# A change to a kernel

A Trainium2 kernel in Tile for eight cores. Each change is traced through the code before it is run; then its result is given, and at the end why.

## The inputs

From the reference program:

~~~python
kernel_name = 'mk_seq_preln_d2_jaxref_r8_9adbea'
~~~

The reference program's inputs, by name, type and shape, before any split over the cores:

~~~text
L0_attn_x: bfloat16 [8, 256, 128]
L0_attn_w_qkv: bfloat16 [384, 128]
L0_attn_w_out: bfloat16 [128, 128]
L0_ffn_w_gate_w: bfloat16 [128, 8]
L0_ffn_w_gate_b: bfloat16 [8]
L0_ffn_W1: bfloat16 [8, 128, 32]
L0_ffn_b1: bfloat16 [8, 32]
L0_ffn_W2: bfloat16 [8, 32, 128]
L0_ffn_b2: bfloat16 [8, 128]
L1_attn_w_kv_down: bfloat16 [128, 128]
L1_attn_w_kv_up: bfloat16 [128, 2048]
L1_attn_w_q: bfloat16 [128, 1024]
L1_attn_w_out: bfloat16 [1024, 128]
L1_ffn_w_in: bfloat16 [512, 128]
L1_ffn_w_out: bfloat16 [128, 256]
L1_ffn_w1: bfloat16 [512, 128]
L1_ffn_w2: bfloat16 [8, 128, 256]
L1_ffn_wg: bfloat16 [2, 128]
L1_ffn_we: bfloat16 [8, 128]
L1_ffn_gb: bfloat16 [2]
L1_ffn_eb: bfloat16 [8]
~~~

## The kernel

This version passes the check below.

~~~python
import ml_dtypes
import numpy as np
import concourse.bass as bass
import concourse.tile as tile
from concourse import bass_isa, mybir
F32 = mybir.dt.float32
BF16 = mybir.dt.bfloat16
I32 = mybir.dt.int32
ALU = mybir.AluOpType
ACT = mybir.ActivationFunctionType
AX = mybir.AxisListType
GROUPS = [list(range(8))]
NEG = -30000.0
def input_shard_spec():
    return {"L0_attn_x": (("core_a", "core_b", "hbm"), None, None)}
def _consts():
    p = np.arange(128)
    ident = np.eye(128)
    keep = (p[:, None] <= p[None, :]).astype(np.float64)
    neg = np.where(p[:, None] <= p[None, :], 0.0, -1e30)
    s = np.arange(256)
    w = np.where(s[:, None] > s[None, :], 1.0, 0.0) + np.where(s[:, None] == s[None, :], -512.0, 0.0)
    w0, w1 = w[0::2], w[1::2]
    bd = np.zeros((128, 16, 9))
    for h in range(16):
        bd[h * 8 : h * 8 + 8, h, :] = 1.0
    jm = np.zeros((128, 4))
    jm[p, (p // 8) % 4] = 1.0
    sel = np.zeros((128, 16))
    sel[p[:48], p[:48] % 16] = 1.0
    negkq = np.where(p[:, None] <= p[None, :], 0.0, NEG)
    parts = [ident, np.eye(128) - 1.0 / 128, jm, bd.reshape(128, 144), keep, neg, w0, w1, negkq, sel]
    names = ["ident", "cen", "jm", "bd", "keep", "neg", "w0", "w1", "negkq", "sel"]
    offs, o = {}, 0
    for n, a in zip(names, parts):
        offs[n] = (o, a.shape[1])
        o += a.shape[1]
    return np.concatenate(parts, 1).astype(ml_dtypes.bfloat16), offs
def bc(ap, axis, n):
    a = ap.unsqueeze(axis)
    shape = list(a.shape)
    shape[axis] = n
    return a.broadcast_to(shape)
def kernel(tc: tile.TileContext, ins: dict, outs: list) -> None:
    nc = tc.nc
    out = outs[0]
    cdata, offs = _consts()
    V, S, P, T = nc.vector, nc.scalar, nc.gpsimd, nc.tensor
    with (
        tc.sbuf_pool(name="cst", bufs=1) as cst,
        tc.sbuf_pool(name="act", bufs=1) as sb,
        tc.sbuf_pool(name="work", bufs=2) as wk,
        tc.psum_pool(name="ps", bufs=5) as psp,
        tc.psum_pool(name="px", bufs=1) as pxp,
        tc.psum_pool(name="pt", bufs=2) as ptp,
    ):
        def ps(shape, name, dtype=F32):
            return psp.tile(shape, dtype, name=name, tag="ps")
        def psx(shape, name, dtype=F32):
            return pxp.tile(shape, dtype, name=name, tag="px")
        def pst(shape, name, dtype=F32):
            return ptp.tile(shape, dtype, name=name, tag="pt")
        def mm(o, l, r, start=True, stop=True):
            return T.matmul(o, l, r, start=start, stop=stop, skip_group_check=True)
        def load(eng, name, shape, src):
            t = cst.tile(shape, BF16, name=name)
            eng.dma_start(out=t[:], in_=src)
            return t
        wz = cst.tile([128, 256], BF16, name="wz")
        V.memset(wz[:], 1.0)
        wps = []
        def warm(n):
            for _ in range(n):
                mm(wps[-1], wz[:, 0:128], wz[:])
        blk = lambda a: a.rearrange("(i p) d -> p i d", p=128)
        xb = load(nc.sync, "xb", [128, 2, 128], ins["L0_attn_x"][0, :, :].rearrange("(p i) d -> p i d", i=2))
        cc_dram = nc.inline_tensor(cdata, name="kconsts")
        cb = cst.tile([128, cdata.shape[1]], BF16, name="cb")
        c1 = offs["keep"][0]
        nc.scalar.dma_start(out=cb[:, 0:c1], in_=cc_dram[:, 0:c1])
        wqkv = load(nc.sync, "wqkv", [128, 3, 128], blk(ins["L0_attn_w_qkv"][:, :]))
        nc.scalar.dma_start(out=cb[:, c1:], in_=cc_dram[:, c1:])
        wo0 = load(nc.sync, "wo0", [128, 128], ins["L0_attn_w_out"][:, :])
        wdn = load(nc.sync, "wdn", [128, 128], ins["L1_attn_w_kv_down"][:, :])
        wq = load(nc.sync, "wq", [128, 1024], ins["L1_attn_w_q"][:, :])
        wup = load(nc.sync, "wup", [128, 2048], ins["L1_attn_w_kv_up"][:, :])
        wg0 = load(nc.gpsimd, "wg0", [128, 8], ins["L0_ffn_w_gate_w"][:, :])
        gb0 = load(nc.gpsimd, "gb0", [128, 8], ins["L0_ffn_w_gate_b"][:].unsqueeze(0).broadcast_to([128, 8]))
        w1e = load(nc.gpsimd, "w1e", [128, 8, 32], ins["L0_ffn_W1"][:, :, :].rearrange("e d h -> d e h"))
        w2e = load(nc.gpsimd, "w2e", [128, 2, 128], blk(ins["L0_ffn_W2"][:, :, :].flatten_outer_dims()))
        b1b = load(nc.gpsimd, "b1b", [128, 2], ins["L0_ffn_b1"][:, :].flatten().rearrange("(j p) -> p j", p=128))
        b2e = load(nc.gpsimd, "b2e", [8, 128], ins["L0_ffn_b2"][:, :])
        wo1 = load(nc.sync, "wo1", [128, 8, 128], blk(ins["L1_attn_w_out"][:, :]))
        win = cst.tile([128, 8, 128], BF16, name="win")
        nc.sync.dma_start(out=win[:, 0:4], in_=blk(ins["L1_ffn_w_in"][:, :]))
        nc.sync.dma_start(out=win[:, 4:8], in_=blk(ins["L1_ffn_w1"][:, :]))
        wof = load(nc.sync, "wof", [128, 256], ins["L1_ffn_w_out"][:, :])
        w2f = load(nc.sync, "w2f", [128, 8, 256], ins["L1_ffn_w2"][:, :, :].rearrange("e d h -> d e h"))
        wge = cst.tile([10, 128], BF16, name="wge")
        nc.gpsimd.dma_start(out=wge[0:2], in_=ins["L1_ffn_wg"][:, :])
        nc.gpsimd.dma_start(out=wge[2:10], in_=ins["L1_ffn_we"][:, :])
        b10 = cst.tile([128, 10], BF16, name="b10")
        nc.gpsimd.dma_start(out=b10[:, 0:2], in_=ins["L1_ffn_gb"][:].unsqueeze(0).broadcast_to([128, 2]))
        nc.gpsimd.dma_start(out=b10[:, 2:10], in_=ins["L1_ffn_eb"][:].unsqueeze(0).broadcast_to([128, 8]))
        def c(name):
            o, n = offs[name]
            return cb[:, o : o + n]
        ident = c("ident")
        RSQRT, EXP = "abs_reciprocal_sqrt_and_small", "exp_and_others"
        S.preload_act_table_set(RSQRT)
        eps = cst.tile([128, 1], F32, name="eps")
        V.memset(eps[:], 1e-5)
        ENG = {mybir.EngineType.PE, mybir.EngineType.DVE, mybir.EngineType.Activation, mybir.EngineType.Pool}
        ones = cst.tile([128, 1], BF16, name="ones")
        V.memset(ones[:], 1.0)
        ones32 = cst.tile([128, 1], F32, name="ones32")
        V.memset(ones32[:], 1.0)
        ident32 = cst.tile([128, 128], F32, name="ident32")
        jm = cst.tile([128, 4], F32, name="jm")
        def transposes(dst, srcs, eng, nrow=128):
            n = len(srcs)
            pt = pst([128, 8, 128], "ptr", BF16)
            for i, s_ in enumerate(srcs):
                T.transpose(pt[:, i, 0:nrow], s_, ident[0:nrow, 0:nrow])
            if eng is S:
                S.copy(dst, pt[:, 0:n, 0:nrow])
            else:
                eng.tensor_copy(dst, pt[:, 0:n, 0:nrow])
        def ln_tiles(nm):
            return [sb.tile([128, 2, k], F32, name=n + nm) for n, k in (("st", 6), ("mv", 2), ("rs", 1))]
        def ln_stats(xf, tiles):
            st, mv, rs = tiles
            for i in (0, 1):
                V.bn_stats(st[:, i, :], xf[i])
            for i in range(2):
                V.bn_aggr(mv[:, i, :], st[:, i, :])
            S.activation(rs[:], mv[:, :, 1:2], ACT.Abs_reciprocal_sqrt, bias=eps[:])
        def residual(x, xp, tiles):
            st, mv, rs = tiles
            for i in range(2):
                V.bn_stats(st[:, i, :], xp[i])
                S.copy(x[:, i, :], xp[i])
            for i in range(2):
                V.bn_aggr(mv[:, i, :], st[:, i, :])
            S.activation(rs[:], mv[:, :, 1:2], ACT.Abs_reciprocal_sqrt, bias=eps[:])
        def ln_xn(xf, tiles, between=None):
            st, mv, rs = tiles
            xn = wk.tile([128, 2, 128], BF16, name="xn")
            for i in range(2):
                V.tensor_scalar(xn[:, i, :], xf[:, i, :], mv[:, i, 0:1], rs[:, i], ALU.subtract, ALU.mult)
                if between and i == 0:
                    between()
            return xn
        def ln_T(xn, nm, split=True):
            xnT = sb.tile([128, 256], BF16, name="xnT_" + nm)
            xnTv = xnT[:].rearrange("d (p i) -> d i p", i=2)
            pts = [ps([128, 128], "ptx", BF16) for i in range(2)]
            for i in range(2):
                T.transpose(pts[i][:], xn[:, i, :], ident)
            for i in range(2):
                if split is None or (i == 1 and split):
                    S.copy(xnTv[:, i, :], pts[i][:])
                else:
                    V.tensor_copy(xnTv[:, i, :], pts[i][:])
            return xnT
        def raw_logits(xf, x32, lp, w32, W):
            xp = ps([128, 2, 128], "xTp")
            for i in range(2):
                T.transpose(xp[:, i, :], xf[:, i, :], ident32[:])
            S.copy(x32[:], xp[:])
            warm(W)
            for i in range(2):
                mm(lp[:, i, :], x32[:, i, :], w32, i == 0)
        P.tensor_copy(ident32[:], ident)
        b1f = cst.tile([128, 2], F32, name="b1f")
        va = sb.tile([128, 2, 16, 65], BF16, name="va")
        P.memset(va[:, :, :, 64:65], 1.0)
        v1 = sb.tile([128, 2, 16, 9], BF16, name="v1")
        P.memset(v1[:, :, :, 8:9], 1.0)
        wqkvT = cst.tile([128, 3, 128], BF16, name="wqkvT")
        wdo = cst.tile([128, 2, 128], BF16, name="wdo")
        wdT, wo0T = wdo[:, 0], wdo[:, 1]
        wqT = cst.tile([128, 8, 128], BF16, name="wqT")
        wdkT = cst.tile([128, 8, 128], BF16, name="wdkT")
        am = cst.tile([128, 8, 2, 128], BF16, name="am")
        winT = cst.tile([128, 8, 128], BF16, name="winT")
        wofT = cst.tile([128, 2, 128], BF16, name="wofT")
        w2T = cst.tile([128, 2, 8, 128], BF16, name="w2T")
        wgeT = cst.tile([128, 10], BF16, name="wgeT")
        wgec = cst.tile([128, 11], F32, name="wgec")
        b11 = cst.tile([128, 11], F32, name="b11")
        wp_w2 = []
        x2h = sb.tile([128, 2, 2, 128], BF16, name="x2h")
        def split_hi_lo(h, x):
            P.tensor_copy(h[:, 0], x[:])
            P.tensor_tensor(h[:, 1], x[:], h[:, 0], ALU.subtract)
        latT = cst.tile([128, 256], BF16, name="latT")
        wgc = cst.tile([128, 8], F32, name="wgc")
        with tc.manual_schedule(engines=ENG):
            V.tensor_copy(jm[:], c("jm"))
            wps.append(psx([128, 256], "warm")[:])
            warm(13)
            wq_pt = pst([128, 3, 128], "ptr3", BF16)
            for i in range(3):
                T.transpose(wq_pt[:, i, :], wqkv[:, i, :], ident)
            warm(3)
            lna = ln_tiles("a0")
            ln_stats([xb[:, 0, :], xb[:, 1, :]], lna)
            S.preload_act_table_set(EXP)
            V.tensor_copy(wqkvT[:], wq_pt[:, 0:3, :])
            xn = ln_xn(xb, lna)
            xnT = ln_T(xn, "a0")
            warm(3)
            qk_ps = ps([128, 2, 256], "qkps")
            for j in (1, 0):
                mm(qk_ps[:, j, :], wqkvT[:, j, :], xnT[:])
            kv_ps = ps([128, 2, 2, 128], "kvps")
            for i in range(2):
                mm(kv_ps[:, i], xnT[:, i * 128 : i * 128 + 128], wqkvT[:, 1:3, :])
            phiT = sb.tile([128, 2, 256], BF16, name="phiT")
            qx = sb.tile([128, 4, 256], BF16, name="qx")
            eqk = sb.tile([128, 2, 256], BF16, name="eqk")
            rq = sb.tile([128, 256], F32, name="rq")
            phik = sb.tile([128, 128], BF16, name="phik")
            ekk = sb.tile([128, 128], BF16, name="ekk")
            S.activation(eqk[:, 1, :], qk_ps[:, 1, :], ACT.Exp)
            S.activation(rq[:], qk_ps[:, 0, :], ACT.Relu, scale=-1.0)
            S.activation(eqk[:, 0, :], rq[:], ACT.Exp, scale=-1.0)
            S.activation(rq[:, 0:128], kv_ps[:, 0, 0, :], ACT.Relu, scale=-1.0)
            S.activation(ekk[:], rq[:, 0:128], ACT.Exp, scale=-1.0)
            V.tensor_scalar(eqk[:, 1, :], eqk[:, 1, :], 1.0, None, ALU.min)
            for j in (1, 0):
                V.scalar_tensor_tensor(phiT[:, j, :], qk_ps[:, j, :], 0.0, eqk[:, j, :], ALU.max, ALU.add)
            pt_wd = pst([128, 2, 128], "ptw", BF16)
            T.transpose(pt_wd[:, 0, :], wdn[:], ident)
            T.transpose(pt_wd[:, 1, :], wo0[:], ident)
            pt_wq = pst([128, 8, 128], "ptq", BF16)
            for j in range(8):
                T.transpose(pt_wq[:, j, :], wq[:, 128 * j : 128 * j + 128], ident)
            for j in range(4):
                if j == 3:
                    S.activation(qx[:, j, :], phiT[:, 0, :], ACT.Copy, scale=jm[:, j : j + 1])
                else:
                    V.tensor_scalar(qx[:, j, :], phiT[:, 0, :], jm[:, j : j + 1], None, ALU.mult)
            V.scalar_tensor_tensor(phik[:], kv_ps[:, 0, 0, :], 0.0, ekk[:], ALU.max, ALU.add)
            S.copy(wdo[:], pt_wd[:])
            S.copy(v1[:, :, :, 0:8], kv_ps[:, :, 1, :].rearrange("p i (h e) -> p i h e", e=8))
            at0 = sb.tile([128, 2, 16, 128], BF16, name="at0")
            keep = c("keep")
            def wdk(j, alloc=pst):
                wp = alloc([128, 4, 128], "wdkps")
                for u in range(4):
                    mm(wp[:, u, :], wup[:, 128 * (4 * j + u) : 128 * (4 * j + u) + 128], wdT)
                return wp
            def score(i, g):
                sp = ps([128, 4, 128], "scps")
                r = slice(32 * g, 32 * g + 32)
                mm(sp[:], phiT[r, 1, i * 128 : i * 128 + 128], qx[r, :, i * 128 : i * 128 + 128])
                return sp
            def masked(i, g, sp, how):
                dst = at0[:, i, 4 * g : 4 * g + 4, :]
                if how == "V":
                    V.tensor_tensor(dst, sp[:], bc(keep, 1, 4), ALU.mult)
                elif how == "M":
                    mm(sp[:], ident, bc(c("neg"), 1, 4), False, True)
                    S.activation(dst, sp[:], ACT.Relu)
                else:
                    S.copy(dst, sp[:])
                    P.affine_select(dst, dst, pattern=[[0, 4], [1, 128]], compare_op=ALU.is_ge, fill=0.0, base=0, channel_multiplier=-1)
            warm(5)
            u01, u00, u03, u02, u11 = score(0, 1), score(0, 0), score(0, 3), score(0, 2), score(1, 1)
            masked(0, 1, u01, "P")
            masked(0, 0, u00, "V")
            masked(0, 3, u03, "P")
            masked(0, 2, u02, "V")
            masked(1, 1, u11, "P")
            u13, u10 = score(1, 3), score(1, 0)
            masked(1, 3, u13, "M")
            u12 = score(1, 2)
            masked(1, 0, u10, "V")
            masked(1, 2, u12, "V")
            P.tensor_copy(b1f[:], b1b[:])
            P.tensor_copy(b11[:, 0:10], b10[:])
            P.tensor_tensor(b11[:, 10:11], b11[:, 1:2], b11[:, 0:1], ALU.subtract)
            s_ps = ps([128, 144], "sps")
            mm(s_ps[:], phik[:], v1[:, 0].rearrange("p h e -> p (h e)"))
            sbd = sb.tile([128, 144], BF16, name="sbd")
            V.tensor_tensor(sbd[:], s_ps[:], c("bd"), ALU.mult)
            oT = sb.tile([128, 256], BF16, name="oT")
            den = sb.tile([128, 2, 16], F32, name="den")
            o0 = sb.tile([128, 2, 16, 8], BF16, name="o0")
            def numer(i):
                nps = ps([128, 16, 9], "nps")
                for k, g in enumerate((0, 1, 2, 3) if i == 0 else (1, 3, 0, 2)):
                    for h in range(4 * g, 4 * g + 4):
                        mm(nps[:, h, :], at0[:, i, h, :], v1[:, i, h, :], k == 0 and h == 4 * g, i == 0)
                if i == 1:
                    mm(nps[:].rearrange("p h e -> p (h e)"), phiT[:, 0, 128:256], sbd[:], False, True)
                return nps
            def norm(i, nps):
                V.tensor_scalar(den[:, i], nps[:, :, 8], 1e-6, None, ALU.max)
                V.reciprocal(den[:, i], den[:, i])
                V.tensor_tensor(o0[:, i], nps[:, :, 0:8], bc(den[:, i], 2, 8), ALU.mult)
                pt = ps([128, 128], "pto", BF16)
                T.transpose(pt[:], o0[:, i].rearrange("p h e -> p (h e)"), ident)
                return pt
            def amul(par, j):
                wp = pst([128, 4, 128], "amps")
                b = 64 * par
                for u in range(4):
                    mm(wp[:, u, :], wqT[b : b + 64, 4 * j + u, :], wdkT[b : b + 64, 4 * j + u, :])
                return am[:, 4 * j : 4 * j + 4, par, :], wp[:]
            def am_copy(prod, lo=0, hi=4, eng=S):
                dst, wp = prod
                if eng is S:
                    S.activation(dst[:, lo:hi], wp[:, lo:hi], ACT.Copy, scale=0.125)
                else:
                    V.tensor_scalar(dst[:, lo:hi], wp[:, lo:hi], 0.125, None, ALU.mult)
            n0 = numer(0)
            wpk = [wdk(0)]
            S.copy(wdkT[:, 0:4, :], wpk[0][:])
            n1 = numer(1)
            gp = ps([128, 8], "gp")
            mm(gp[:], c("cen"), wg0[:])
            S.copy(wqT[:], pt_wq[:])
            S.copy(wgc[:], gp[:])
            S.preload_act_table_set(RSQRT)
            warm(2)
            wpk.append(wdk(1, ps))
            pt0 = norm(0, n0)
            pt1 = norm(1, n1)
            V.tensor_copy(oT[:, 0:128], pt0[:])
            V.tensor_copy(wdkT[:, 4:6, :], wpk[1][:, 0:2])
            V.tensor_copy(oT[:, 128:256], pt1[:])
            V.tensor_copy(wdkT[:, 6:8, :], wpk[1][:, 2:4])
            x1p = [ps([128, 128], "op0") for i in range(2)]
            for i in range(2):
                mm(x1p[i][:], ident, xb[:, i, :], True, False)
            for i in range(2):
                mm(x1p[i][:], oT[:, i::2], wo0T, False, True)
            x1 = sb.tile([128, 2, 128], F32, name="x1")
            lnb = ln_tiles("f0")
            residual(x1, [t[:] for t in x1p], lnb)
            S.preload_act_table_set("gelu_and_others")
            x32 = sb.tile([128, 2, 128], F32, name="x32_f0")
            warm(4)
            xTp = ps([128, 2, 128], "xTp")
            for i in range(2):
                T.transpose(xTp[:, i, :], x1[:, i, :], ident32[:])
            am00 = amul(0, 0)
            am10 = amul(1, 0)
            x1h = sb.tile([128, 2, 2, 128], BF16, name="x1h")
            split_hi_lo(x1h, x1)
            xn = ln_xn(x1, lnb, lambda: V.tensor_copy(x32[:], xTp[:]))
            am_copy(am00, 0, 2, V)
            warm(1)
            lp = ps([128, 2, 8], "lgp")
            for i in range(2):
                mm(lp[:, i, :], x32[:, i, :], wgc[:], i == 0)
            xnT = ln_T(xn, "f0", None)
            vv = ps([128, 2, 256], "vv")
            v8 = ps([8, 256], "v8")
            x2t = [ps([128, 136], "f0ps") for i in range(2)]
            x2p = [t[:, 0:128] for t in x2t]
            cnt_ps = x2t[0][0:1, 128:136]
            def expert_ident():
                for i in range(2):
                    for k in range(2):
                        mm(x2p[i], ident, x1h[:, k, i, :], k == 0, False)
            expert_ident()
            pt_win = psx([128, 8, 128], "ptwin", BF16)
            for j in range(8):
                T.transpose(pt_win[:, j, :], win[:, j, :], ident)
            h_ps = ps([128, 2, 256], "hps")
            wps.append(h_ps[:, 0, :])
            for j in range(2):
                mm(h_ps[:, j, :], w1e[:, 4 * j : 4 * j + 4, :].rearrange("p e h -> p (e h)"), xnT[:])
            am_copy(am00, 2, 4)
            rs = lnb[2]
            lg = sb.tile([128, 2, 8], F32, name="lg")
            top = sb.tile([128, 2, 8], F32, name="top")
            un = sb.tile([128, 2, 8], BF16, name="un")
            for i in range(2):
                V.scalar_tensor_tensor(lg[:, i, :], lp[:, i, :], rs[:, i], gb0[:], ALU.mult, ALU.add)
            for i in range(2):
                V.max(top[:, i, :], lg[:, i, :])
            unx = sb.tile([128, 2, 8, 32], BF16, name="unx")
            for i in (1, 0):
                V.tensor_scalar(un[:, i, :], lg[:, i, :], top[:, i, 1:2], None, ALU.is_lt)
                (P if i else V).tensor_copy(unx[:, i], bc(un[:, i], 2, 32))
            lga = sb.tile([128, 9, 16], F32, name="lga")
            with tc.collective(replica_groups=GROUPS, shared_outs=[lga[:, 0:8, :]], sems=1) as cc:
                (recv,) = cc.sems
                inc = cc.remote_dma_broadcast_einops(lga[:, 0:8, :], lg[:].rearrange("p a b -> p (a b)"), remote_sem=recv, repeat="R p f -> S p R f")
                cc.wait_inc(recv, inc, acquire=[lga[:, 0:8, :]])
            hg = sb.tile([128, 2, 256], BF16, name="hg")
            hm = sb.tile([128, 2, 256], BF16, name="hm")
            sel8 = sb.tile([8, 256], BF16, name="sel8")
            flag = sb.tile([1, 1], F32, name="flag")
            few = sb.tile([1, 8], F32, name="few")
            x2 = sb.tile([128, 2, 128], F32, name="x2")
            lnc = ln_tiles("a1")
            def selection():
                for j in range(2):
                    for i in range(2):
                        mm(vv[:, j, :], unx[:, i, 4 * j : 4 * j + 4, :].rearrange("p e h -> p (e h)"), c("w%d" % i), j == 0 and i == 0, i == 1)
            def expert_selected():
                for i in range(2):
                    mm(v8[:], un[:, i, :], c("w%d" % i), i == 0, i == 1)
                V.tensor_scalar(sel8[:], v8[:], -384.0, None, ALU.is_ge)
            def expert_mask():
                for j in range(2):
                    V.scalar_tensor_tensor(hm[:, j, :], vv[:, j, :], -384.0, hg[:, j, :], ALU.is_ge, ALU.mult)
            def expert_out():
                for i in range(2):
                    mm(x2p[i], sel8[:, i::2], b2e[:], False, False)
                for i in range(2):
                    mm(x2p[i], hm[:, 0, i::2], w2e[:, 0, :], False, False)
                for i in range(2):
                    mm(x2p[i], hm[:, 1, i::2], w2e[:, 1, :], False, True)
            for j in range(2):
                S.activation(hg[:, j, :], h_ps[:, j, :], ACT.Gelu, bias=b1f[:, j : j + 1])
            S.preload_act_table_set(RSQRT)
            for i in range(2):
                mm(cnt_ps, ones[:], un[:, i, :], False, i == 1)
            V.tensor_scalar(few[:], cnt_ps, 128.0, None, ALU.is_lt, ALU.add, accum_out=flag[:])
            expert_selected()
            selection()
            am01 = amul(0, 1)
            am_copy(am10)
            expert_mask()
            V.tensor_copy(winT[:], pt_win[:])
            rv = nc.values_load(flag[0:1, 0:1].bitcast(I32), min_val=0, max_val=2**31 - 1)
            expert_out()
            with tc.If(rv > 0):
                S.preload_act_table_set(EXP)
                V.tensor_copy(lga[:, 8, :], lg[:].rearrange("p i e -> p (i e)"))
                la = lga[:].rearrange("p r (i e) -> p (r i) e", e=8)
                tpa = sb.tile([128, 18, 8], F32, name="tpa")
                gz = sb.tile([128, 18, 8], F32, name="gz")
                gs = sb.tile([128, 18], F32, name="gs")
                gm = sb.tile([128, 18, 8], F32, name="gm")
                for k in range(18):
                    V.max(tpa[:, k, :], la[:, k, :])
                V.tensor_tensor(gz[:], la, tpa[:, :, 0:1].broadcast_to([128, 18, 8]), ALU.subtract)
                S.activation(gz[:], gz[:], ACT.Exp)
                V.tensor_tensor(gm[:], la, tpa[:, :, 1:2].broadcast_to([128, 18, 8]), ALU.is_ge)
                V.tensor_reduce(gs[:], gz[:], AX.X, ALU.add)
                V.reciprocal(gs[:], gs[:])
                V.tensor_tensor(gm[:], gm[:], gz[:], ALU.mult)
                V.tensor_tensor(gm[:], gm[:], bc(gs[:], 2, 8), ALU.mult)
                dsum = sb.tile([128, 16], F32, name="dsum")
                V.tensor_reduce(dsum[:], gm[:, 0:16, :].rearrange("p (r i) e -> p (i e) r", i=2), AX.X, ALU.add)
                V.tensor_scalar(dsum[:], dsum[:], 1e-6, None, ALU.add)
                V.reciprocal(dsum[:], dsum[:])
                route = sb.tile([128, 16], F32, name="route")
                V.scalar_tensor_tensor(route[:], gm[:, 16:18, :].rearrange("p i e -> p (i e)"), 8.0, dsum[:], ALU.mult, ALU.mult)
                parts = sb.tile([128, 3, 16], BF16, name="parts")
                rest = sb.tile([128, 2, 16], F32, name="rest")
                V.tensor_copy(parts[:, 0, :], route[:])
                V.tensor_tensor(rest[:, 0, :], route[:], parts[:, 0, :], ALU.subtract)
                V.tensor_copy(parts[:, 1, :], rest[:, 0, :])
                V.tensor_tensor(rest[:, 1, :], rest[:, 0, :], parts[:, 1, :], ALU.subtract)
                V.tensor_copy(parts[:, 2, :], rest[:, 1, :])
                rt_ps = h_ps[0:48, 0, 0:64].bitcast(BF16)
                T.transpose(rt_ps, parts[:].rearrange("p k c -> p (k c)"), ident)
                rT = sb.tile([48, 128], BF16, name="rT")
                V.tensor_copy(rT[:], rt_ps)
                junk = [[sb.tile([128, 256], BF16, name="junk%d%d" % (k, i)) for i in range(2)] for k in range(2)]
                rank = [sb.tile([128, 2, 4], F32, name="rank%d" % k) for k in range(2)]
                for k in range(4):
                    rb = (h_ps, vv)[k % 2]
                    es_ = (2 * (k // 2) + 4 * (k % 2), 2 * (k // 2) + 4 * (k % 2) + 1)
                    for q, e_ in enumerate(es_):
                        for i in range(2):
                            hot = c("sel")[0:48, 8 * i + e_ : 8 * i + e_ + 1].broadcast_to([48, 128])
                            mm(rb[:, q, 128 * i : 128 * i + 128], hot, rT[:], q == 0 and i == 0, True)
                    for q, e_ in enumerate(es_):
                        for i in range(2):
                            r1 = route[:, 8 * i + e_ : 8 * i + e_ + 1]
                            acc = rank[k % 2][:, i, e_ % 4 : e_ % 4 + 1]
                            if k % 2 == 0:
                                V.tensor_scalar(junk[0][i][:], rb[:, q, :], r1, None, ALU.is_gt, ALU.add, accum_out=acc)
                            else:
                                S.activation(junk[1][i][:], rb[:, q, :], ACT.Sign, bias=r1, scale=-1.0, accum_out=acc)
                V.scalar_tensor_tensor(un[:, :, 0:4], rank[0][:], 127.5, un[:, :, 0:4], ALU.is_gt, ALU.max)
                V.scalar_tensor_tensor(un[:, :, 4:8], rank[1][:], -0.5, un[:, :, 4:8], ALU.is_lt, ALU.max)
                V.tensor_copy(unx[:], bc(un[:], 3, 32))
                expert_ident()
                selection()
                expert_selected()
                expert_mask()
                expert_out()
                S.preload_act_table_set(RSQRT)
            warm(3)
            am11 = amul(1, 1)
            residual(x2, x2p, lnc)
            am_copy(am11, 0, 2, V)
            warm(2)
            S.preload_act_table_set(EXP)
            am_copy(am01)
            warm(4)
            xn = ln_xn(x2, lnc)
            xnT = ln_T(xn, "a1", False)
            am_copy(am11, 2, 4, V)
            warm(3)
            split_hi_lo(x2h, x2)
        def w2_T(j, eng, alloc):
            pt = alloc([128, 8, 128], "ptw2", BF16)
            for e_ in range(8):
                T.transpose(pt[:, e_, :], w2f[:, e_, 128 * j : 128 * j + 128], ident)
            if eng:
                eng.copy(w2T[:, j], pt[:])
            return pt
        gT = sb.tile([128, 16, 256], BF16, name="gT")
        e0 = sb.tile([128, 16, 256], BF16, name="e0")
        e1 = sb.tile([128, 16, 128], BF16, name="e1")
        gmm = []
        def gproj(h2, eng):
            gp_ = ps([128, 2, 256], "gps")
            for u in range(2):
                last = mm(gp_[:, u, :], am[:, h2, u, :], xnT[:])
            gmm.append(last.ins)
            if eng is S:
                S.copy(gT[:, 2 * h2 : 2 * h2 + 2, :], gp_[:])
            else:
                V.tensor_copy(gT[:, 2 * h2 : 2 * h2 + 2, :], gp_[:])
        def causal(a):
            P.affine_select(a, a, pattern=[[0, a.shape[1]], [1, 128]], compare_op=ALU.is_ge, fill=0.0, base=0, channel_multiplier=-1)
        def sc0(h2, masked=False):
            p0 = ps([128, 2, 256], "t0")
            mm(p0[:], xnT[:, 0:128], gT[:, 2 * h2 : 2 * h2 + 2, :], True, not masked)
            if masked:
                mm(p0[:, :, 0:128], ident, bc(c("neg"), 1, 2), False, True)
            S.activation(e0[:, 2 * h2 : 2 * h2 + 2, :], p0[:], ACT.Exp)
            if not masked:
                causal(e0[:, 2 * h2 : 2 * h2 + 2, 0:128])
        exps = []
        def sc1(h4, masked=False):
            p1 = psx([128, 4, 128], "t1")
            mm(p1[:], xnT[:, 128:256], gT[:, 4 * h4 : 4 * h4 + 4, 128:256], True, not masked)
            if masked:
                mm(p1[:], ident, bc(c("neg"), 1, 4), False, True)
            exps.append(S.activation(e1[:, 4 * h4 : 4 * h4 + 4, :], p1[:], ACT.Exp).ins)
            if not masked:
                causal(e1[:, 4 * h4 : 4 * h4 + 4, :])
        def vproj(i, u):
            pv = ps([128, 8, 64], "pv")
            mm(pv[:].rearrange("p h d -> p (h d)"), latT[:, 128 * i : 128 * i + 128], wup[:, 1024 + 512 * u : 1536 + 512 * u])
            S.copy(va[:, i, 8 * u : 8 * u + 8, 0:64], pv[:])
        yb = sb.tile([128, 2, 16, 64], BF16, name="yb")
        yT = sb.tile([128, 8, 256], BF16, name="yT")
        rden = sb.tile([128, 2, 16], F32, name="rden")
        def pv_mm(i, h4, alloc=ps):
            yp = alloc([128, 4, 65], "yp")
            for u in range(4):
                h = 4 * h4 + u
                mm(yp[:, u, :], e0[:, h, 128 * i : 128 * i + 128], va[:, 0, h, :], u == 0, i == 0)
                if i == 1:
                    mm(yp[:, u, :], e1[:, h, :], va[:, 1, h, :], False, True)
            return yp
        def pv_den(i, h4, yp):
            V.reciprocal(rden[:, i, 4 * h4 : 4 * h4 + 4], yp[:, :, 64])
        def pv_norm(i, h4, yp):
            V.tensor_tensor(yb[:, i, 4 * h4 : 4 * h4 + 4, :], yp[:, :, 0:64], bc(rden[:, i, 4 * h4 : 4 * h4 + 4], 2, 64), ALU.mult)
        def pv_(i, h4, alloc=ps, between=None):
            yp = pv_mm(i, h4, alloc)
            pv_den(i, h4, yp)
            if between:
                between()
            pv_norm(i, h4, yp)
        def ytrans(i, w, eng, alloc=pst):
            pt = alloc([128, 4, 128], "pty", BF16)
            for j in range(4):
                T.transpose(pt[:, j, :], yb[:, i, 8 * w + 2 * j : 8 * w + 2 * j + 2, :].rearrange("p h d -> p (h d)"), ident)
            dst = yT[:, 4 * w : 4 * w + 4, 128 * i : 128 * i + 128]
            (S.copy if eng is S else V.tensor_copy)(dst, pt[:, 0:4])
        x3p = [None, None]
        def ident_x2():
            for i in range(2):
                for k in range(2):
                    mm(x3p[i][:], ident, x2h[:, k, i, :], k == 0, False)
        def outproj1():
            for j in range(4):
                for i in range(2):
                    mm(x3p[i][:], yT[:, j, i::2], wo1[:, j, :], False, False)
        with tc.manual_schedule(engines=ENG):
            gp_ = [ps([128, 256], "gps") for u in range(2)]
            for u in range(2):
                mm(gp_[u][:], am[:, 0, u, :], xnT[:])
            V.tensor_copy(gT[:, 0, :], gp_[0][:])
            S.copy(gT[:, 1, :], gp_[1][:])
            lat = pst([128, 256], "lat")
            mm(lat[:], wdn[:], xnT[:])
            S.copy(latT[:], lat[:])
            gproj(1, V)
            sc0(0)
            vproj(0, 0)
            gproj(2, V)
            sc0(1)
            sc1(0)
            pt_wge = pst([128, 10], "ptwge", BF16)
            T.transpose(pt_wge[:], wge[:], ident[0:10, 0:10])
            V.tensor_copy(wgeT[:], pt_wge[:])
            gproj(3, V)
            vproj(1, 0)
            gp = pst([128, 10], "gp1")
            mm(gp[:], c("cen"), wgeT[:])
            V.tensor_copy(wgec[:, 0:10], gp[:])
            V.tensor_tensor(wgec[:, 10:11], wgec[:, 1:2], wgec[:, 0:1], ALU.subtract)
            sc0(2)
            pv_(0, 0, ps, lambda: gproj(4, V))
            sc0(3)
            sc1(1)
            pv_(1, 0, ps, lambda: gproj(5, V))
            vproj(0, 1)
            sc0(4)
            pv_(0, 1, ps, lambda: gproj(6, V))
            sc0(5)
            sc1(2)
            pv_(1, 1, ps, lambda: gproj(7, V))
            vproj(1, 1)
            sc0(6)
            pv_(0, 2, ps, lambda: ytrans(0, 0, V))
            sc0(7, True)
            sc1(3, True)
            y12 = pv_mm(1, 2)
            y03 = pv_mm(0, 3)
            pv_den(1, 2, y12)
            pv_den(0, 3, y03)
            pv_norm(1, 2, y12)
            ytrans(1, 0, S)
            S.preload_act_table_set(RSQRT)
            y13 = pv_mm(1, 3)
            pv_norm(0, 3, y03)
            pv_den(1, 3, y13)
            x3p[0] = ps([128, 128], "op1")
            x3p[1] = ps([128, 128], "op1")
            ident_x2()
            w2_T(0, S, psx)
            okd = sb.tile([128, 2, 16], F32, name="okd")
            oks = sb.tile([128, 1], F32, name="oks")
            flag2 = sb.tile([1, 1], I32, name="flag2")
            V.tensor_scalar(okd[:], rden[:], 1e20, None, ALU.is_lt)
            pv_norm(1, 3, y13)
            V.scalar_tensor_tensor(okd[:], rden[:], 1e-30, okd[:], ALU.is_gt, ALU.mult, accum_out=oks[:])
            ytrans(0, 1, V)
            ok_ps = y03[0:1, 0, 0:1]
            mm(ok_ps, oks[:], ones32[:])
            V.tensor_scalar(flag2[:], ok_ps, 4095.5, None, ALU.is_lt)
            ytrans(1, 1, V)
            outproj1()
        x3 = sb.tile([128, 2, 128], F32, name="x3")
        x32f = sb.tile([128, 2, 128], F32, name="x32_f1")
        lp = ps([128, 2, 11], "lgp")
        lnf = ln_tiles("f1")
        def outproj2():
            for i in range(2):
                for j in range(4, 8):
                    mm(x3p[i][:], yT[:, j, i::2], wo1[:, j, :], False, j == 7)
        with tc.manual_schedule(engines=ENG):
            rv2 = nc.values_load(flag2[0:1, 0:1], min_val=0, max_val=1)
            outproj2()
            with tc.If(rv2 > 0):
                S.preload_act_table_set(EXP)
                s0 = sb.tile([128, 16, 256], F32, name="s0")
                s1 = sb.tile([128, 16, 128], F32, name="s1")
                m0 = sb.tile([128, 16, 256], F32, name="m0")
                m1 = sb.tile([128, 16, 128], F32, name="m1")
                for h2 in range(8):
                    p0 = psx([128, 2, 256], "r0")
                    mm(p0[:], xnT[:, 0:128], gT[:, 2 * h2 : 2 * h2 + 2, :], True, False)
                    mm(p0[:, :, 0:128], ident, bc(c("negkq"), 1, 2), False, True)
                    S.copy(s0[:, 2 * h2 : 2 * h2 + 2, :], p0[:])
                for h4 in range(4):
                    p1 = psx([128, 4, 128], "r1")
                    mm(p1[:], xnT[:, 128:256], gT[:, 4 * h4 : 4 * h4 + 4, 128:256], True, False)
                    mm(p1[:], ident, bc(c("negkq"), 1, 4), False, True)
                    V.tensor_copy(s1[:, 4 * h4 : 4 * h4 + 4, :], p1[:])
                flat = lambda t: t[:].rearrange("p a b -> p (a b)")
                P.partition_all_reduce(flat(m0), flat(s0), 128, bass_isa.ReduceOp.max)
                P.partition_all_reduce(flat(m1), flat(s1), 128, bass_isa.ReduceOp.max)
                V.tensor_tensor(m0[:, :, 128:256], m0[:, :, 128:256], m1[:], ALU.max)
                V.tensor_tensor(s0[:], s0[:], m0[:], ALU.subtract)
                V.tensor_tensor(s1[:], s1[:], m0[:, :, 128:256], ALU.subtract)
                S.activation(e0[:], s0[:], ACT.Exp)
                S.activation(e1[:], s1[:], ACT.Exp)
                for i in range(2):
                    for h4 in range(4):
                        pv_(i, h4, psx)
                    for w in range(2):
                        ytrans(i, w, V, psx)
                ident_x2()
                outproj1()
                outproj2()
                S.preload_act_table_set(RSQRT)
            residual(x3, [t[:] for t in x3p], lnf)
            pt_w2 = w2_T(1, None, pst)
            V.tensor_copy(w2T[:, 1, 0:4], pt_w2[:, 0:4])
            wps.append(pst([128, 256], "warm3")[:])
            xTp = ps([128, 2, 128], "xTp")
            for i in range(2):
                T.transpose(xTp[:, i, :], x3[:, i, :], ident32[:])
            warm(4)
            S.copy(x32f[:], xTp[:])
            S.preload_act_table_set("silu_and_others")
            xn = ln_xn(x3, lnf)
            V.tensor_copy(w2T[:, 1, 4:8], pt_w2[:, 4:8])
            xnT = ln_T(xn, "f1", False)
            for i in range(2):
                mm(lp[:, i, :], x32f[:, i, :], wgec[:], i == 0)
            rs = lnf[2]
            rl = sb.tile([128, 2, 11], F32, name="rl")
            for i in range(2):
                V.scalar_tensor_tensor(rl[:, i, :], lp[:, i, :], rs[:, i], b11[:], ALU.mult, ALU.add)
            dg = rl[:, :, 10:11]
            off = sb.tile([128, 2, 2], F32, name="off")
            V.tensor_scalar(off[:, :, 0:1], dg, 0.0, NEG, ALU.is_gt, ALU.mult)
            V.tensor_scalar(off[:, :, 1:2], dg, 0.0, NEG, ALU.is_le, ALU.mult)
            z9 = sb.tile([128, 2, 9], F32, name="z9")
            V.scalar_tensor_tensor(z9[:, :, 8], dg[:, :, 0], -1.0, dg[:, :, 0], ALU.mult, ALU.min)
            le = sb.tile([128, 2, 2, 4], F32, name="le")
            V.tensor_tensor(le[:], rl[:, :, 2:10].rearrange("p i (g k) -> p i g k", g=2), bc(off[:], 3, 4), ALU.add)
            lv = le[:].rearrange("p i g k -> p i (g k)")
            tp = sb.tile([128, 2, 8], F32, name="tp")
            for i in range(2):
                V.max(tp[:, i, :], lv[:, i, :])
            hh = sb.tile([128, 2, 2, 256], BF16, name="hh")
            ha, hb, sa = [None, None], [None, None], [None, None]
            for w in (1, 0):
                ha[w] = ps([128, 2, 256], "ha")
                hb[w] = ps([128, 2, 256], "hb")
                sa[w] = sb.tile([128, 2, 256], BF16, name="sa%d" % w)
                for u in range(2):
                    mm(ha[w][:, u, :], winT[:, 4 * w + u, :], xnT[:])
                for u in range(2):
                    mm(hb[w][:, u, :], winT[:, 4 * w + 2 + u, :], xnT[:])
            S.activation(sa[1][:], ha[1][:], ACT.Silu)
            V.tensor_tensor(hh[:, 1, 0], hb[1][:, 0], sa[1][:, 0], ALU.mult)
            V.tensor_tensor(z9[:, :, 0:8], lv, tp[:, :, 0:1].broadcast_to([128, 2, 8]), ALU.subtract)
            wse = sb.tile([128, 2, 8], F32, name="wse")
            V.tensor_tensor(wse[:], lv, tp[:, :, 1:2].broadcast_to([128, 2, 8]), ALU.is_ge)
            V.tensor_tensor(hh[:, 1, 1], hb[1][:, 1], sa[1][:, 1], ALU.mult)
            th = sb.tile([128, 2, 9], F32, name="th")
            S.activation(th[:], z9[:], ACT.Tanh, scale=-0.5)
            S.activation(sa[0][:], ha[0][:], ACT.Silu)
            dn = sb.tile([128, 2, 9], F32, name="dn")
            V.tensor_scalar(dn[:], th[:], 1.0, None, ALU.add)
            V.reciprocal(dn[:], dn[:])
            es = sb.tile([128, 2], F32, name="es")
            V.tensor_reduce(es[:], dn[:, :, 0:8], AX.X, ALU.add)
            V.scalar_tensor_tensor(wse[:], dn[:, :, 0:8], -0.5, wse[:], ALU.add, ALU.mult)
            transposes(wofT[:], [wof[:, 128 * j : 128 * j + 128] for j in range(2)], S)
            prod = sb.tile([128, 2, 8, 128], BF16, name="prod")
            yps = {}
            for i in range(2):
                for u in range(2):
                    yps[i, u] = ps([128, 4, 128], "yps")
                for j in range(2):
                    for u in range(2):
                        mm(yps[i, u][:], hh[:, 1, j, i::2], w2T[:, j, 4 * u : 4 * u + 4, :], j == 0, j == 1)
            fs = pst([128, 2, 128], "fsps")
            fp = [psx([128, 128], "f1ps"), pst([128, 128], "f1ps")]
            def prods(i):
                V.tensor_tensor(prod[:, i, 0:4, :], yps[i, 0][:], bc(wse[:, i, 0:4], 2, 128), ALU.mult)
                for e_ in range(4):
                    S.activation(prod[:, i, 4 + e_, :], yps[i, 1][:, e_, :], ACT.Copy, scale=wse[:, i, 4 + e_ : 5 + e_])
            prods(0)
            V.scalar_tensor_tensor(es[:], es[:], -4.0, dn[:, :, 8], ALU.add, ALU.mult)
            V.tensor_tensor(hh[:, 0], hb[0][:], sa[0][:], ALU.mult)
            V.reciprocal(es[:], es[:])
            prods(1)
            for e_ in range(4):
                mm(fp[0][:], ident, prod[:, 0, e_, :], e_ == 0, False)
            for i in range(2):
                for j in range(2):
                    mm(fs[:, i, :], hh[:, 0, j, i::2], wofT[:, j, :], i == 0 and j == 0, j == 1)
            V.tensor_tensor(x3[:], x3[:], fs[:], ALU.add)
            V.tensor_scalar(es[:], es[:], 0.5, None, ALU.mult)
            for e_ in range(4, 8):
                mm(fp[0][:], ident, prod[:, 0, e_, :], False, e_ == 7)
            for e_ in range(8):
                mm(fp[1][:], ident, prod[:, 1, e_, :], e_ == 0, e_ == 7)
            xo = sb.tile([128, 2, 128], BF16, name="xo")
            for i in range(2):
                V.scalar_tensor_tensor(xo[:, i, :], fp[i][:], es[:, i : i + 1], x3[:, i, :], ALU.mult, ALU.add)
        NP = 4
        W = 128 // NP
        every = [sb.tile([128, 8, 256], BF16, name="every%d" % k) for k in range(NP)]
        part = [every[k][W * k : W * k + W] for k in range(NP)]
        xf = xo[:].rearrange("p a b -> p (a b)")
        with tc.collective(replica_groups=GROUPS, shared_outs=part, sems=NP) as cc:
            incs = [
                cc.remote_dma_broadcast_einops(part[k], xf[W * k : W * k + W], remote_sem=cc.sems[k], repeat="R p f -> S p R f")
                for k in range(NP)
            ]
            for k in range(NP):
                cc.wait_inc(cc.sems[k], incs[k], acquire=[part[k]])
        ov = out[:, :, :].rearrange("b (p i) d -> p b (i d)", i=2)
        for k in range(NP):
            (nc.scalar if k % 2 else nc.sync).dma_start(out=ov[W * k : W * k + W], in_=part[k])
~~~

## The check

Each version is built for the chip and then run in the instruction-level simulator with its race detector on. The run must end, and the outputs must be finite and agree with the reference within bounds. A version can fail by a data race, a semaphore race, a deadlock, NaN or inf, wrong values, a read of memory that it has not written, or a refusal by the build. The simulator fills memory that was never written with NaN and refuses most reads of bytes that still belong to an earlier tile. Tile gives a tile its slot at its first write; tiles of one tag take their slots in the order in which the code first writes them, while other ready work may be reordered; a deadlock over slots is found when the kernel is built.

## Change 1, to the kernel above

~~~diff
--- before.py
+++ after.py
@@ -429,7 +429,7 @@
             am01 = amul(0, 1)
             am_copy(am10)
             expert_mask()
-            V.tensor_copy(winT[:], pt_win[:])
+            V.tensor_copy(winT[:, 0:4], pt_win[:, 0:4])
             rv = nc.values_load(flag[0:1, 0:1].bitcast(I32), min_val=0, max_val=2**31 - 1)
             expert_out()
             with tc.If(rv > 0):
@@ -501,6 +501,7 @@
             am_copy(am01)
             warm(4)
             xn = ln_xn(x2, lnc)
+            V.tensor_copy(winT[:, 4:8], pt_win[:, 4:8])
             xnT = ln_T(xn, "a1", False)
             am_copy(am11, 2, 4, V)
             warm(3)
@@ -574,8 +575,14 @@
             for j in range(4):
                 T.transpose(pt[:, j, :], yb[:, i, 8 * w + 2 * j : 8 * w + 2 * j + 2, :].rearrange("p h d -> p (h d)"), ident)
             dst = yT[:, 4 * w : 4 * w + 4, 128 * i : 128 * i + 128]
-            (S.copy if eng is S else V.tensor_copy)(dst, pt[:, 0:4])
+            if eng is None:
+                last_pt.append(pt)
+            elif eng is S:
+                S.copy(dst, pt[:])
+            else:
+                V.tensor_copy(dst, pt[:])
         x3p = [None, None]
+        last_pt = []
         def ident_x2():
             for i in range(2):
                 for k in range(2):
@@ -641,14 +648,15 @@
             okd = sb.tile([128, 2, 16], F32, name="okd")
             oks = sb.tile([128, 1], F32, name="oks")
             flag2 = sb.tile([1, 1], I32, name="flag2")
-            V.tensor_scalar(okd[:], rden[:], 1e20, None, ALU.is_lt)
+            P.tensor_scalar(okd[:], rden[:], 1e20, None, ALU.is_lt)
             pv_norm(1, 3, y13)
-            V.scalar_tensor_tensor(okd[:], rden[:], 1e-30, okd[:], ALU.is_gt, ALU.mult, accum_out=oks[:])
+            P.scalar_tensor_tensor(okd[:], rden[:], 1e-30, okd[:], ALU.is_gt, ALU.mult, accum_out=oks[:])
             ytrans(0, 1, V)
+            ytrans(1, 1, None)
             ok_ps = y03[0:1, 0, 0:1]
             mm(ok_ps, oks[:], ones32[:])
             V.tensor_scalar(flag2[:], ok_ps, 4095.5, None, ALU.is_lt)
-            ytrans(1, 1, V)
+            V.tensor_copy(yT[:, 4:8, 128:256], last_pt[0][:])
             outproj1()
         x3 = sb.tile([128, 2, 128], F32, name="x3")
         x32f = sb.tile([128, 2, 128], F32, name="x32_f1")
@@ -659,8 +667,8 @@
                 for j in range(4, 8):
                     mm(x3p[i][:], yT[:, j, i::2], wo1[:, j, :], False, j == 7)
         with tc.manual_schedule(engines=ENG):
+            outproj2()
             rv2 = nc.values_load(flag2[0:1, 0:1], min_val=0, max_val=1)
-            outproj2()
             with tc.If(rv2 > 0):
                 S.preload_act_table_set(EXP)
                 s0 = sb.tile([128, 16, 256], F32, name="s0")
~~~

### Trace

1. The diff, in order.
- Hunk 1: the `winT` evacuation from `pt_win` (tag `px`, one slot) shrinks to indices 0:4.
- Hunk 2: indices 4:8 are copied later on Vector, between `ln_xn(x2, lnc)` and `ln_T(xn, "a1", False)`.
- Hunk 3: `ytrans` gains `eng is None`, which appends `pt` to `last_pt` instead of copying. The other arms read `pt[:]` rather than `pt[:, 0:4]`.
- Hunk 4: both `okd` operations move to GpSimd, including the one with `accum_out=oks[:]`. The transposes of `ytrans(1, 1)` move ahead of the `ok_ps` matmul, and their copy follows `flag2`.
- Hunk 5: `outproj2()` now comes before `values_load` of `flag2`.

2. Coverage of `winT`. The tile is [128, 8, 128]. The first copy fills 0..3 and the second 4..7. Readers are `winT[:, 4 * w + u, :]` and `winT[:, 4 * w + 2 + u, :]`, with w in (1, 0) and u in (0, 1). They cover 4,5,6,7 and then 0,1,2,3, all in the third manual block. Both writes precede every read in the code, so Tile records the dependency. No element is missed.

3. Does the longer life of `pt_win` collide in `px`? The slot's earlier user is the `warm` tile, and `wps` gains `h_ps[:, 0, :]` after the win transposes. Every later `warm` call in that block therefore writes `h_ps`. Between `expert_ident()` and the second copy, `amul` takes `pst`, while `selection`, `expert_out` and `raw` products use `ps` tiles. The first `If` body uses `h_ps`, `vv`, `v8` and `x2p`, with no `psx`. The next `px` tile is `t1` of `sc1(0)` in the second manual block, whose first write follows the new copy in code. On Vector the copy waits only for the eight transposes, completed long before. On TensorE, `sc1(0)` waits for the release by that copy, and nothing before the copy waits for `sc1(0)`. No cycle and no stale slot.

4. Is the half-bank read safe from a bank conflict? `pt_win` is 8 * 128 * 2 = 2048 bytes, one bank, and no other tile shares it. TensorE has finished writing it when Vector reads, by the data dependency. Vector may read bf16 PSUM. Closed.

5. The renamed slices in `ytrans`. `pt` is allocated as [128, 4, 128], so `pt[:]` equals `pt[:, 0:4]`. `last_pt = []` is executed before any call of `ytrans`, and the closure finds it at call time. Only `ytrans(1, 1, None)` appends, so `last_pt[0]` is that tile. In the `If`, `ytrans(i, w, V, psx)` takes the Vector arm. The deferred destination `yT[:, 4:8, 128:256]` is the same as 4 * w .. 4 * w + 4 and 128 * i .. 128 * i + 128 at w = 1, i = 1. The index matches.

6. Slots of tag `pt` (two). Order: `lat`, `ptwge`, `gp1`, then `pty` for (0,0), (1,0), (0,1), (1,1). `w2_T(0, S, psx)` uses `px`. When (1,1) is first written, the slot of (1,0) is needed, released by the ScalarE copy in `ytrans(1, 0, S)`; that copy waits only for its transposes. Tile (0,1) can be live beside (1,1): two slots, two tiles. The later `ptw2` and `warm3` wait for Vector copies that stand earlier on Vector. No wait loops back.

7. The reordered engines, run by hand. TensorE: transposes (0,1), transposes (1,1), `mm(ok_ps, ...)`, `outproj1`. Vector: `pv_norm(1, 3)`, copy (0,1), `flag2`, copy (1,1). GpSimd: compare, then compare-multiply with sum. Transposes (1,1) need `yb[:, 1, 8:16]`, written by `pv_norm(1, 2)` and `pv_norm(1, 3)`, both already ahead on Vector. `ok_ps` needs `oks` from GpSimd, which needs `rden` from the Vector `pv_den` calls; the last is `pv_den(1, 3, y13)`, before this point. `flag2` waits for the matmul, and copy (1,1) follows. No step waits on a later step of its own queue.

8. `ok_ps = y03[0:1, 0, 0:1]` overwrites one element of `y03`. The last reader of `y03` is `pv_norm(0, 3, y03)`, earlier on Vector. The `ps` tiles live here are y12, y03, y13 and two `op1`: five of five, unchanged. `start=True` touches only the bank of `y03`. It closes.

9. GpSimd operands. `rden`, `okd` and `oks` are all SBUF F32, so the rule that GpSimd cannot touch PSUM is met. The second operation reads `okd` in place on the same partitions, and each core owns its own 16. The Trainium skill's warning about consecutive Pool instructions concerns a different core's partitions, so it does not bite.

10. Does `accum_out` work on GpSimd? The Trainium skill describes an accumulator output for VectorE and for ScalarE; for GpSimd it does not say. No printed line refuses it, and the passing code has no Pool instruction with `accum_out`. If accepted, the sum is over 32 values per partition; `ones32` adds 128 partitions to 4096, against 4095.5. The value stays correct. Refusal by the build remains a possibility that the printed lines cannot settle.

11. Hunk 5. `outproj2` reads `yT[:, 4:8]`, complete after copy (1,1), and its stop at j = 7 precedes the `If` in both orders. `flag2` is written in the previous block; the register load waits for it by dependency. Inside the `If`, `ident_x2()` restarts the accumulation with start at k == 0. Control flow is unchanged.

12. Weighing. Slots, banks, indices and ordering close. The riskiest new access is the accumulating Pool instruction; its operands are legal SBUF F32, and `mm(ok_ps, oks[:], ones32[:])` takes its result through a tracked dependency. The expectation is a pass, with a build refusal of that instruction as the main alternative.

Verdict before the run: it passes the check (chance of passing: 60 in 100).

### Result

The version was refused by the build.

~~~text
ValueError: I-895: Engine Pool is invalid for TensorScalarPtr instruction. Must be DVE. A scalar_tensor_tensor runs only on the Vector engine (DVE), and the compiler refuses the program. Use nc.vector.scalar_tensor_tensor
~~~

## Trying a fix

The message refuses a `scalar_tensor_tensor` on engine Pool and says that it runs only on the Vector engine. Hunk 4 set it off by turning `V.scalar_tensor_tensor(okd[:], rden[:], 1e-30, okd[:], ...)` into a `P.` call. Step 10 weighed only `accum_out=oks[:]` on GpSimd; the message names the instruction itself, so dropping the accumulator would not cure it. A repair can issue this operation on Vector and still deliver the row sums in `oks` for `mm(ok_ps, oks[:], ones32[:])`. Splitting it into other Pool instructions would need a separate free-axis sum. The compare `P.tensor_scalar` is a different call and may stay on GpSimd. No other printed `scalar_tensor_tensor` is on `P`; all the rest use `V`.

~~~diff
--- before.py
+++ after.py
@@ -651,5 +651,5 @@
             P.tensor_scalar(okd[:], rden[:], 1e20, None, ALU.is_lt)
             pv_norm(1, 3, y13)
-            P.scalar_tensor_tensor(okd[:], rden[:], 1e-30, okd[:], ALU.is_gt, ALU.mult, accum_out=oks[:])
+            V.scalar_tensor_tensor(okd[:], rden[:], 1e-30, okd[:], ALU.is_gt, ALU.mult, accum_out=oks[:])
             ytrans(0, 1, V)
             ytrans(1, 1, None)
~~~

The refused instruction returns to the form that the passing kernel uses. It now waits for the Pool compare that writes `okd`; that compare needs only `rden`, complete after `pv_den(1, 3, y13)`, earlier on Vector, so no cycle forms. The `pt` tiles (0,1) and (1,1) still fill two slots. The remaining risk is `P.tensor_scalar` with `ALU.is_lt`, since the message's instruction name TensorScalarPtr could also cover it; its text blames only the other call. Chance of passing: 85 in 100.

The patched version passed the check.

The run confirms that only the product had to leave Pool: the Pool compare with one immediate was accepted, and the whole version passed, though not run on a chip. No run tested any other hunk alone. The patch cures the fault and gives up one of the two operations moved to GpSimd. The "separate free-axis sum" is needed only while `oks` is one column; a wider matmul output could be tested and counted on Vector.

## Why change 1 failed

What decides is which engine may execute the kind of instruction. Memory space and dtype play no part, and neither does the accumulator output. The rule comes from the build's own message. Before the change the build accepted these lines because the `scalar_tensor_tensor` was issued through `V`.

On a chip. The build refuses this version, so no program exists and nothing reaches a chip.

The trace in hindsight. Step 10 went wrong. It stood at the right line, asked only "Does `accum_out` work on GpSimd?", and left a build refusal as something that "the printed lines cannot settle". Step 9 had checked the memory and partitions of the operands and took it unchecked that the operation itself exists on Pool. Step 12 then leaned on operands that "are legal SBUF F32", though legal operands do not make a legal instruction.

The printed code gave a hint, not proof. In the passing kernel `P` issues `tensor_copy`, `tensor_tensor`, `memset`, `affine_select` and `partition_all_reduce`. The rule itself had to be known.

Two smaller slips. Step 3 speaks of "`raw` products", but `raw_logits` is never called. Step 8 rightly rests the overwrite on the last read of `y03`, but it counts `y12` and `y13` as live at the `ok_ps` matmul, though their last reads, `pv_norm(1, 2, y12)` and `pv_norm(1, 3, y13)`, come before it. No `ps` tile is first written there, so nothing rests on that count.

The first run stopped at the build and tested none of the trace's other closings. The patched version ran with the other hunks in place and passed, which agrees with those closings for the hunks taken together.

To carry over. When an instruction moves from Vector to GpSimd, check that the operation itself may run on Pool before checking its operands; `scalar_tensor_tensor` is Vector-only, while a `tensor_scalar` with an immediate was accepted on Pool here.
